# A change to a kernel

A Trainium2 kernel in Tile for eight cores. Each change is traced through the code before it is run; then its result is given, and at the end why.

## The inputs

From the reference program:

~~~python
kernel_name = 'mk_adaln_d1_jaxref_r4_da4f79'
~~~

The reference program's inputs, by name, type and shape, before any split over the cores:

~~~text
L0_attn_x: bfloat16 [4, 512, 512]
L0_attn_W_qkv: bfloat16 [1536, 512]
L0_attn_b_qkv: bfloat16 [1536]
L0_attn_W_out: bfloat16 [512, 512]
L0_attn_b_out: bfloat16 [512]
L0_ffn_Wg: bfloat16 [8, 512, 512]
L0_ffn_Wu: bfloat16 [8, 512, 512]
L0_ffn_Wd: bfloat16 [8, 512, 512]
L0_ffn_Ga: bfloat16 [2, 512, 64]
L0_ffn_Gb: bfloat16 [2, 64, 512]
L0_ffn_Ua: bfloat16 [2, 512, 64]
L0_ffn_Ub: bfloat16 [2, 64, 512]
L0_ffn_Da: bfloat16 [2, 512, 64]
L0_ffn_Db: bfloat16 [2, 64, 512]
L0_ffn_Wr: bfloat16 [512, 8]
L0_ffn_temperature: bfloat16 [1]
L0_c: bfloat16 [4, 512]
L0_wmod: bfloat16 [512, 3072]
~~~

## The kernel

This version passes the check below. Parts that the changes do not touch are left out, as marked.

~~~python
import math
import ml_dtypes
import numpy as np
from concourse import bass, mybir
from concourse.libnrt import get_dma_mask_from_physical, logical_to_physical_core_id, PhysicalAddress
F32 = mybir.dt.float32
BF = mybir.dt.bfloat16
F16 = mybir.dt.float16
ALU = mybir.AluOpType
# ... lines 10 to 15 stand in the diff
        "L0_c": (("core_a", "core_b"), None),
        "L0_attn_W_qkv": ("hbm", None),
        "L0_attn_b_qkv": ("hbm",),
    }
def _rank_pa(arm, r):
    base = arm.logical - arm.logical % 8
    phys = logical_to_physical_core_id(base + r, arm.node_id_4, trn_type="TRN2")
    return PhysicalAddress.from_phys(phys, node_id=arm.node_id_4)
def kernel(tc, ins, outs):
    nc = tc.nc
    out = outs[0]
    V, S, P, T = nc.vector, nc.scalar, nc.gpsimd, nc.tensor
    x = ins["L0_attn_x"]
    wq = ins["L0_attn_W_qkv"]
    bq = ins["L0_attn_b_qkv"]
    wo = ins["L0_attn_W_out"]
    bo = ins["L0_attn_b_out"]
    wmod = ins["L0_wmod"]
    cin = ins["L0_c"]
    pos = np.arange(512)[None, :]
    fr = 1.0 / 10000.0 ** (np.arange(0, 32, 2, dtype=np.float32) / 32)
    th = (fr.astype(np.float32)[:, None] * pos.astype(np.float32))
    cs, sn = np.cos(th), np.sin(th)
    cos32 = np.concatenate([cs, cs], 0)
    sin32 = np.concatenate([-sn, sn], 0)
    cosf = np.tile(cos32, (4, 1)).astype(np.float32)
    sinf = np.tile(sin32, (4, 1)).astype(np.float32)
    small = np.zeros((128, 16), np.float32)
    small[1::32, 0] = small[4::32, 0] = 1.0
    small[:, 1] = -0.5
    cf = np.concatenate([cosf, sinf, np.eye(128, dtype=np.float32), small], 1)
    cb = np.zeros((128, 656 + 96 + 256), np.float32)
    cb[:, 0:128] = np.eye(128)
    cb[:, 128:256] = np.where(np.arange(128)[None, :] > np.arange(128)[:, None], -30000.0, 0.0)
    cb[0::32, 256:384] = 1.0
# ... lines 51 to 57 stand in the diff
    dcf = nc.inline_tensor(cf, name="cf")
    dcb = nc.inline_tensor(cb.astype(ml_dtypes.bfloat16), name="cb")
    with tc.sbuf_pool(name="per", bufs=1) as per, tc.psum_pool(name="psA", bufs=2) as psA, \
            tc.psum_pool(name="psO", bufs=2) as psO, tc.psum_pool(name="psT", bufs=2) as psT, \
            tc.sbuf_pool(name="at2", bufs=1) as at2:
        wm25 = per.tile([128, 4, 4, 512], BF, name="wm25")
        halves = []
        def bank(dt=F32, shape=(512,)):
            n_ = 512 if dt == F32 else 1024
            if not halves or halves[0][0] != dt:
                halves.clear()
                t_ = psA.tile([128, 2, n_], dt, tag="a", name="bk")
                halves.extend([(dt, t_[:, 0, :]), (dt, t_[:, 1, :])])
            return halves.pop(0)[1]
        at = per
        at1_cm = tc.sbuf_pool(name="at1", bufs=1)
        at1 = at1_cm.__enter__()
        wk_cm = tc.sbuf_pool(name="wk1", bufs=2)
        wk = wk_cm.__enter__()
        xt = at1.tile([128, 4, 512], BF, name="xt")
        nc.sync.dma_start(out=xt[:], in_=x[0].rearrange("(t p) d -> p t d", p=128))
        ct = per.tile([128, 4], BF, name="ct")
        nc.scalar.dma_start(out=ct[:], in_=cin[0].rearrange("(k p) -> p k", p=128))
        wm01 = at1.tile([128, 4, 2, 512], BF, name="wm01")
        wmv = wmod.rearrange("(k p) (s c) -> p k s c", p=128, s=6)
        wqn = at1.tile([128, 6, 512], BF, name="wqn")
        nc.sync.dma_start(out=wqn[:], in_=wq.rearrange("(t p) d -> p t d", p=128))
        cbt = per.tile([128, 1008], BF, name="cbt")
        nc.scalar.dma_start(out=cbt[:], in_=dcb[:, :])
        nc.scalar.dma_start(out=wm01[:], in_=wmv[:, :, 0:2, :])
        cft = per.tile([128, 1024 + 128 + 16], F32, name="cft")
        nc.sync.dma_start(out=cft[:], in_=dcf[:, :])
        idht = per.tile([128, 128], F16, name="idht")
        nc.gpsimd.dma_start(out=idht[:], in_=dch[:, :])
        idh = idht[:]
        bqr = at1.tile([1, 768], BF, name="bqr")
        nc.scalar.dma_start(out=bqr[:], in_=bq.rearrange("(a n) -> a n", a=1))
        won = per.tile([128, 4, 512], BF, name="won")
        nc.sync.dma_start(out=won[:], in_=wo.rearrange("(t p) d -> p t d", p=128))
        nc.sync.dma_start(out=wm25[:], in_=wmv[:, :, 2:6, :])
        bor = per.tile([1, 512], BF, name="bor")
        nc.gpsimd.dma_start(out=bor[:], in_=bo.rearrange("(a n) -> a n", a=1))
        tmpb = per.tile([128, 1], BF, name="tmpb")
        nc.gpsimd.dma_start(out=tmpb[:], in_=ins["L0_ffn_temperature"].rearrange("(a n) -> a n", a=1).broadcast_to([128, 1]))
        wrt = per.tile([128, 4, 8], BF, name="wrt")
        nc.gpsimd.dma_start(out=wrt[:], in_=ins["L0_ffn_Wr"].rearrange("(k p) e -> p k e", p=128))
        pid = nc.sync.partition_id()
        xo = per.tile([128, 2, 512], BF, name="xo")
        nc.sync.dma_start(out=xo[:], in_=x[0, bass.ds((pid % 2) * 256, 256), :].rearrange("(i p) d -> p i d", p=128))
        ga_n = per.tile([128, 2, 4, 64], BF, name="ga_n")
# ... lines 108 to 122 stand in the diff
                t_ = pool.tile([128, 4, 512], BF, name=f"{n_}{e}")
                eng.dma_start(out=t_[:], in_=ins["L0_ffn_" + n_][e].rearrange("(k p) f -> p k f", p=128))
                wts[n_, e] = t_[:]
        load_w(0, per, nc.sync)
        load_w(1, per, nc.sync)
        cosf_t, sinf_t = cft[:, 0:512], cft[:, 512:1024]
        idf, sml = cft[:, 1024:1152], cft[:, 1152:1168]
        idb, msk, sel = cbt[:, 0:128], cbt[:, 128:256], cbt[:, 256:384]
        selR, bsel = cbt[:, 384:512], cbt[0:1, 512:528]
        ones1 = per.tile([1, 128], BF, name="ones1")
        V.memset(ones1[:], 1.0)
        modc = per.tile([128, 6, 4], F32, name="modc")
        woT = [wm25[:, 3, 0, :], wm25[:, 3, 1, :], wm25[:, 3, 2, :], wm25[:, 3, 3, :]]
        osend = [per.tile([128, 2, 2, 2, 128], BF, name=f"osend{g}") for g in range(2)]
        orecv = [per.tile([128, 2, 512], BF, name=f"orecv{g}") for g in range(2)]
        x1 = per.tile([128, 2, 512], F32, name="x1")
        gab = per.tile([128, 512], F32, name="gab")
        gbb = per.tile([128, 512], F32, name="gbb")
        ew = per.tile([128, 2, 8], F32, name="ew")
        if True:
            st6 = at1.tile([128, 4, 6], F32, name="st6")
            mv = at.tile([128, 4, 2], F32, name="mv")
            for t in range(4):
                V.bn_stats(st6[:, t, :], xt[:, t, :])
                V.bn_aggr(mv[:, t, :], st6[:, t, :])
            sg = at.tile([128, 4], F32, name="sg")
            S.activation(sg[:], ct[:], ACT.Tanh, scale=0.5)
            V.tensor_scalar(sg[:], sg[:], 0.5, 0.5, op0=ALU.mult, op1=ALU.add)
            sc = at.tile([128, 4], F32, name="sc")
            V.tensor_tensor(sc[:], sg[:], ct[:], op=ALU.mult)
            sc2 = at.tile([128, 4, 2], BF, name="sc2")
            V.tensor_copy(sc2[:, :, 0], sc[:])
            V.tensor_tensor(sc2[:, :, 1], sc[:], sc2[:, :, 0], op=ALU.subtract)
            def mods(lo, hi):
                wsrc, o_ = (wm01, 0) if lo == 0 else (wm25, 2)
                mp = psT.tile([128, 6, 4, 2], F32, tag="t", name="mp")
                for s_ in range(lo, hi):
                    for j in range(4):
                        for k in range(4):
                            T.matmul(mp[:, s_, j, :], wsrc[:, k, s_ - o_, j * 128:(j + 1) * 128], sc2[:, k, :], start=(k == 0), stop=(k == 3))
                mlo = at.tile([128, 6, 4], F32, name=f"mlo{lo}")
                S.activation(mlo[:, lo:hi], mp[:, lo:hi, :, 1], ACT.Copy)
                V.tensor_tensor(modc[:, lo:hi], mp[:, lo:hi, :, 0], mlo[:, lo:hi], op=ALU.add)
            wT = [at1.tile([128, 768], BF, name=f"wT{k}") for k in range(4)]
            for k in range(4):
                wp = bank(BF)[:, 0:768]
                for t in range(6):
                    T.transpose(wp[:, t * 128:(t + 1) * 128], wqn[:, t, k * 128:(k + 1) * 128], idb)
                (S.activation if k % 2 == 0 else (lambda o_, i_, f_: V.tensor_copy(o_, i_)))(wT[k][:].rearrange("p (t h i) -> p t h i", t=3, h=8), wp.rearrange("p (h t i) -> p t h i", t=3, h=8), ACT.Copy)
            bqv = bqr[:].rearrange("p (h t i) -> p t h i", t=3, h=8)
            mods(0, 2)
            ca1 = at.tile([128, 4], F32, name="ca1")
            V.tensor_scalar(ca1[:], modc[:, 1, :], 1.0, None, op0=ALU.add)
# ... lines 176 to 179 left out
            for src, o in ((ca1[:], 0), (modc[:, 0, :], 3)):
                sb_ = src.unsqueeze(2).broadcast_to([128, 4, 3])
                V.tensor_copy(c8h[:, :, o:o + 3], sb_)
                V.tensor_tensor(c8l[:, :, o:o + 3], sb_, c8h[:, :, o:o + 3], op=ALU.subtract)
            xsh = [at1.tile([128, 512], BF, name=f"xsh{k}") for k in range(4)]
            xsl = [at1.tile([128, 512], BF, name=f"xsl{k}") for k in range(4)]
            for k in range(4):
                xp = bank(BF)[:, 0:512]
                for t in range(4):
                    T.transpose(xp[:, t * 128:(t + 1) * 128], xt[:, t, k * 128:(k + 1) * 128], idb)
                S.activation(xsh[k][:], xp, ACT.Copy, scale=ca1[:, k:k + 1])
                V.scalar_tensor_tensor(xsl[k][:], xp, ca1[:, k:k + 1], xsh[k][:], op0=ALU.mult, op1=ALU.subtract)
            ve = at.tile([128, 4], F32, name="ve")
            V.tensor_scalar(ve[:], mv[:, :, 1], 1e-5, None, op0=ALU.add)
            rst = at.tile([128, 4], F32, name="rst")
            P.tensor_tensor(rst[:], ve[:], sml[:, 1:2].broadcast_to([128, 4]), op=ALU.pow)
            std = at.tile([128, 4], F32, name="std")
            V.tensor_tensor(std[:], ve[:], rst[:], op=ALU.mult)
            ngm = at.tile([128, 4], F32, name="ngm")
            V.tensor_scalar(ngm[:], mv[:, :, 0], -1.0, None, op0=ALU.mult)
            f8a = at1.tile([128, 4, 4, 32], BF, name="f8")
            P.memset(f8a[:], 0.0)
            f8 = f8a[:].rearrange("p t g c -> p t g c")[:, :, 0, :]
            for src, h0, h1, l0 in ((ngm, 0, 1, 2), (std, 3, 4, 5), (rst, 6, 6, 7)):
# ... lines 204 to 206 left out
                V.tensor_tensor(f8[:, :, l0], src[:], f8[:, :, h0], op=ALU.subtract)
            for g_ in range(1, 4):
                P.tensor_copy(f8a[:, :, g_, 0:8], f8a[:, :, 0, 0:8])
            r8p = psT.tile([128, 512], BF, tag="t", name="r8p")
            for t in range(4):
                T.transpose(r8p[:, t * 128:(t + 1) * 128], f8a[:, t].rearrange("p g c -> p (g c)"), idb)
            rows8 = at1.tile([128, 512], BF, name="rows8")
            S.activation(rows8[:], r8p[:], ACT.Copy)
            rp_ = psO.tile([128, 512], F32, tag="o", name="rp")
# ... lines 216 to 219 left out
            V.tensor_tensor(cosR[:], rp, cosf_t, op=ALU.mult)
            V.tensor_tensor(sinR[:], rp, sinf_t, op=ALU.mult)
            rowsC = at1.tile([128, 768], BF, name="rowsC")
            lv = sml[:, 0:1]
            lv2 = at.tile([128, 1], F32, name="lv2")
            V.tensor_scalar(lv2[:], lv, -2.0, 1.0, op0=ALU.mult, op1=ALU.add)
            for c0, c1 in ((0, 512), (512, 768)):
                up = psT.tile([128, 512], F32, tag="t", name="up")
                w_ = c1 - c0
                for c8, st_ in ((c8h, True), (c8l, False)):
                    for k in range(4):
                        T.matmul(up[32 * k:32 * k + 32, 0:w_], c8[:, k, :], wT[k][:, c0:c1], start=st_, stop=(not st_ and k > 0), skip_group_check=True, tile_position=(0, 32 * k))
                T.matmul(up[0:16, 0:w_], bsel, bqv[:, c0 // 256:c1 // 256], start=False, stop=True, skip_group_check=True)
                uh = wk.tile([128, 512], BF, name="uh")
                S.activation(uh[:, 0:w_], up[:, 0:w_], ACT.Copy)
                ut = wk.tile([128, 512], F32, tag="f2k", bufs=6, name="ut")
                V.tensor_scalar(ut[:, 0:w_], uh[:, 0:w_], lv2[:], None, op0=ALU.mult)
                V.scalar_tensor_tensor(rowsC[:, c0:c1], up[:, 0:w_], lv, ut[:, 0:w_], op0=ALU.mult, op1=ALU.add)
            swap = [(i + 16) % 32 for i in range(32)]
            qh, ql, kh, kl = {}, {}, {}, {}
            vt = at2.tile([128, 4, 8, 64], F16, name="vt")
            def proj(g, t_, dh, dl):
                pp = bank()
                hs = slice(t_ * 256 + g * 128, t_ * 256 + g * 128 + 128)
# ... lines 244 to 247 left out
                sh = wk.tile([128, 512], F32, tag="f2k", bufs=6, name="sh")
                V.stream_shuffle(sh[:], pp, swap)
                t1 = wk.tile([128, 512], F32, tag="f2k", bufs=6, name="t1")
                V.tensor_tensor(t1[:], pp, cosR[:], op=ALU.mult)
                t2 = wk.tile([128, 512], F32, tag="f2k", bufs=6, name="t2")
                P.tensor_tensor(t2[:], sh[:], sinR[:], op=ALU.mult)
                qr = wk.tile([128, 512], F32, tag="f2k", bufs=6, name="qr")
                P.tensor_tensor(qr[:], t1[:], t2[:], op=ALU.add)
                dh[g] = at2.tile([128, 512], BF, tag="qk", bufs=8, name=f"h{t_}{g}")
                dl[g] = at2.tile([128, 512], BF, tag="qk", bufs=8, name=f"l{t_}{g}")
                S.activation(dh[g][:], qr[:], ACT.Copy)
                V.tensor_tensor(dl[g][:], qr[:], dh[g][:], op=ALU.subtract)
            def projv(t):
                pp = bank()[:, 0:256]
                ts = slice(t * 128, (t + 1) * 128)
# ... lines 263 to 272 left out
            def st_score(u):
                g, ib, pr = order[u]
                n = (ib + 1) * 128
                isl = slice(ib * 128, n)
# ... lines 277 to 289 left out
            def st_exp(u):
# ... lines 291 to 293 left out
                d["pf"] = at2.tile([128, 2, 512], F16, tag="pf", bufs=4, name="pf")
                for q in range(2):
                    K(S.activation(d["pf"][:, q, 0:n], d["sp"][:, q, 0:n], ACT.Exp, bias=d["mx"][:, q:q + 1], scale=isc, accum_out=d["sm"][:, q:q + 1]))
            def st_norm(u):
                d = un[u]
                n = d["n"]
                d["pn"] = at2.tile([128, 2, 512], F16, tag="pn", bufs=4, name="pn")
                K(V.reciprocal(d["sm"][:], d["sm"][:]))
                for q in range(2):
                    K(V.tensor_scalar(d["pn"][:, q, 0:n], d["pf"][:, q, 0:n], d["sm"][:, q:q + 1], None, op0=ALU.mult))
            def st_tr(u):
                for q in range(2):
                    for jb in range(order[u][1] + 1):
                        K(T.transpose(tall[q][:, jb * 128:(jb + 1) * 128], un[u]["pn"][:, q, jb * 128:(jb + 1) * 128], idh))
            def st_ev(u, q):
                n = un[u]["n"]
                pt = at2.tile([128, 512], F16, tag="pt", bufs=4, name="pt")
                if q:
                    K(S.activation(pt[:, 0:n], tall[q][:, 0:n], ACT.Copy))
# ... lines 313 to 315 left out
            def st_av(u):
                g, ib, pr = order[u]
                op = oalls[g][:, ib * 128:ib * 128 + 128]
                for jb in range(ib + 1):
                    for hl in range(2):
                        for q in range(2):
                            p0 = 64 * pr + 32 * q
                            K(T.matmul(op[p0:p0 + 32, :], vt[:, jb, 4 * g + 2 * pr + q, 32 * hl:32 * hl + 32], un[u]["pt", q][:, jb * 128:(jb + 1) * 128],
                                       start=(jb == 0 and hl == 0), stop=(jb == ib and hl == 1), skip_group_check=True))
            def st_out(u, lo_):
                g, ib, pr = order[u]
                if pr:
                    op = oalls[g][:, ib * 128:ib * 128 + 128]
                    if not lo_:
                        K(S.activation(osend[g][:, ib // 2, 0, ib % 2, :], op, ACT.Copy))
                    else:
                        K(V.tensor_tensor(osend[g][:, ib // 2, 1, ib % 2, :], op, osend[g][:, ib // 2, 0, ib % 2, :], op=ALU.subtract))
                        if ib == 0:
                            exchange(g)
            def exchange(g):
                for arm in tc.SwitchCoreId([mybir.EngineType.Pool], n=512):
                    par = arm.logical % 2
                    for tgt in (0, 1):
                        pa = _rank_pa(arm, arm.logical % 8 - par + tgt)
                        mask = get_dma_mask_from_physical(arm.pa.phys, pa.phys)
                        cc.remote_dma(orecv[g][:, par, :], osend[g][:, tgt].rearrange("p a b c -> p (a b c)"),
                                      remote_sem=cc.sems[g], pid=pa.pnc, routing_id=pa.rid, dma_engine_mask=mask)
# ... lines 343 to 349 left out
            cm = tc.collective(replica_groups=GROUPS, shared_outs=[orecv[0][:], orecv[1][:]], sems=2)
            cc = cm.__enter__()
            wk_cm.__exit__(None, None, None)
            at1_cm.__exit__(None, None, None)
            late_cm = tc.sbuf_pool(name="late", bufs=1)
            late = late_cm.__enter__()
            wk_cm = tc.sbuf_pool(name="wk2", bufs=2)
            wk = wk_cm.__enter__()
            mods(2, 6)
            tall = [psT.tile([128, 512], F16, tag="t", name=f"tall{q}") for q in range(2)]
            oalls = [psO.tile([128, 512], F32, tag="o", name=f"oall{q}") for q in range(2)]
            nu = len(order)
            st_score(0)
            for n_ in range(nu + 3):
                if 0 <= n_ - 3 < nu:
                    st_out(n_ - 3, 0)
                if 0 <= n_ - 2 < nu:
                    st_tr(n_ - 2)
                if n_ < nu:
                    st_max(n_)
                if 0 <= n_ - 2 < nu:
                    st_ev(n_ - 2, 1)
                if n_ < nu:
                    st_exp(n_)
                if n_ + 1 < nu:
                    st_score(n_ + 1)
                if 0 <= n_ - 2 < nu:
                    st_ev(n_ - 2, 0)
                if 0 <= n_ - 1 < nu:
                    st_norm(n_ - 1)
                if 0 <= n_ - 3 < nu:
                    st_out(n_ - 3, 1)
                if 0 <= n_ - 2 < nu:
                    st_av(n_ - 2)
            for g in range(2):
                cc.wait_inc(cc.sems[g], 32, acquire=[orecv[g][:]])
            cm.__exit__(None, None, None)
            wts[("Wg", 6)], wts[("Wu", 6)], wts[("Wd", 6)] = (wm25[:].rearrange("p k s c -> p (k s c)")[:, 2048 * m_:2048 * m_ + 2048].rearrange("p (k f) -> p k f", k=4) for m_ in range(3))
            for e in (2, 3, 4, 5, 7):
                load_w(e, late, nc.sync)
            for n_ in ("Wg", "Wu", "Wd"):
                nc.sync.dma_start(out=wts[n_, 6], in_=ins["L0_ffn_" + n_][6].rearrange("(k p) f -> p k f", p=128))
            gcl = at.tile([128, 2, 4], F32, name="gcl")
            for i_, s_ in ((0, 2), (1, 5)):
                sgn = at.tile([128, 4], F32, name=f"sgn{i_}")
                V.tensor_scalar(sgn[:], modc[:, s_, :], 0.0, 2.0, op0=ALU.is_ge, op1=ALU.mult)
                V.tensor_scalar(sgn[:], sgn[:], -1.0, None, op0=ALU.add)
                ab = at.tile([128, 4], F32, name=f"ab{i_}")
                V.tensor_scalar(ab[:], modc[:, s_, :], -1.0, None, op0=ALU.mult)
                V.tensor_tensor(ab[:], ab[:], modc[:, s_, :], op=ALU.max)
                V.tensor_scalar(ab[:], ab[:], 0.25, None, op0=ALU.max)
                V.tensor_tensor(gcl[:, i_, :], ab[:], sgn[:], op=ALU.mult)
            onesf = at.tile([128, 128], F32, name="onesf")
            V.memset(onesf[:], 1.0)
            for i_, dst in ((0, gab), (1, gbb)):
                gp = bank()
                for k in range(4):
                    dg = wk.tile([128, 128], F32, name="dg")
                    V.tensor_scalar(dg[:], idf, gcl[:, i_, k:k + 1], None, op0=ALU.mult)
                    T.matmul(gp[:, k * 128:(k + 1) * 128], onesf[:], dg[:], start=True, stop=True)
                S.activation(dst[:], gp, ACT.Copy)
            for k in range(4):
                wp = bank(BF)[:, 0:512]
                for t in range(4):
                    T.transpose(wp[:, t * 128:(t + 1) * 128], won[:, t, k * 128:(k + 1) * 128], idb)
                S.activation(woT[k], wp, ACT.Copy)
            mv2 = at.tile([128, 2, 2], F32, name="mv2")
            ve2 = at.tile([128, 2], F32, name="ve2")
            rs2 = at.tile([128, 2], F32, name="rs2")
            cb1 = at.tile([128, 4], F32, name="cb1")
            V.tensor_scalar(cb1[:], modc[:, 4, :], 1.0, None, op0=ALU.add)
            it = at.tile([128, 1], F32, name="it")
            tc.keep_in_program_order(V.tensor_copy(it[:], tmpb[:]))
            V.reciprocal(it[:], it[:])
            wrf = at.tile([128, 4, 8], F32, name="wrf")
            V.tensor_tensor(wrf[:], wrt[:], cb1[:].unsqueeze(2).broadcast_to([128, 4, 8]), op=ALU.mult)
            wrh = at.tile([128, 4, 8], BF, name="wrh")
            V.tensor_copy(wrh[:], wrf[:])
            wrl = at.tile([128, 4, 8], BF, name="wrl")
            V.tensor_tensor(wrl[:], wrf[:], wrh[:], op=ALU.subtract)
            sbh = at.tile([128, 4, 128], BF, name="sbh")
            sbl = at.tile([128, 4, 128], BF, name="sbl")
            sb_ = modc[:, 3, :].unsqueeze(2).broadcast_to([128, 4, 128])
            P.tensor_copy(sbh[:], sb_)
            P.tensor_tensor(sbl[:], sb_, sbh[:], op=ALU.subtract)
            cp = psT.tile([128, 8], F32, tag="t", name="cp")
            for k in range(4):
                T.matmul(cp[:], sbh[:, k, :], wrt[:, k, :], start=(k == 0), stop=False)
                T.matmul(cp[:], sbl[:, k, :], wrt[:, k, :], start=False, stop=(k == 3))
            crow = at.tile([128, 8], F32, name="crow")
# ... lines 440 to 449 stand in the diff
                    T.matmul(pp, orecv[k % 2][:, k // 2, 256 + ib * 128:256 + ib * 128 + 128], woT[k], start=False, stop=False)
                T.matmul(pp, ones1[:], bor[:], start=False, stop=True)
                V.tensor_tensor(x1[:, ib, :], pp, gab[:], op=ALU.mult)
# ... lines 453 to 464 stand in the diff
                hh_ = at2.tile([128, 512], BF, tag="qk", bufs=8, name="lnh")
# ... lines 466 to 624 stand in the diff
~~~

## The check

Each version is built for the chip and then run in the instruction-level simulator with its race detector on. The run must end, and the outputs must be finite and agree with the reference within bounds. A version can fail by a data race, a semaphore race, a deadlock, NaN or inf, wrong values, a read of memory that it has not written, or a refusal by the build. The simulator fills memory that was never written with NaN and refuses most reads of bytes that still belong to an earlier tile. Tile gives a tile its slot at its first write; tiles of one tag take their slots in the order in which the code first writes them, while other ready work may be reordered; a deadlock over slots is found when the kernel is built.

## Change 1, to the kernel above

~~~diff
--- before.py
+++ after.py
@@ -10,6 +10,7 @@
 ACT = mybir.ActivationFunctionType
 AX = mybir.AxisListType
 GROUPS = [list(range(8))]
+CAP = 56
 def input_shard_spec():
     return {
         "L0_attn_x": (("core_a", "core_b"), None, None),
@@ -51,7 +52,7 @@
     cb[6:8, 384:512] = 1.0
     cb[0, 512 + 3:512 + 6] = 1.0
     cb[:, 528:656] = np.where(np.arange(128)[None, :] < np.arange(128)[:, None], -30000.0, 0.0)
-    cb[:, 656:752] = np.arange(1, 97)[None, :]
+    cb[:, 656:752] = np.where(np.arange(96) < CAP, np.arange(1, 97), 512)[None, :]
     cb[:, 752:880] = np.triu(np.ones((128, 128)))
     cb[:, 880:1008] = 1.0
     dch = nc.inline_tensor(np.eye(128, dtype=np.float16), name="ch")
@@ -108,15 +109,17 @@
         ua_n = per.tile([128, 2, 4, 64], BF, name="ua_n")
         da_n = per.tile([128, 2, 4, 64], BF, name="da_n")
         gub = per.tile([128, 2, 512], BF, name="gub")
-        db_t = per.tile([64, 2, 512], BF, name="db_t")
+        db_t = per.tile([128, 512], BF, name="db_t")
         for t_, n_ in ((ga_n, "Ga"), (ua_n, "Ua"), (da_n, "Da")):
             nc.sync.dma_start(out=t_[:], in_=ins["L0_ffn_" + n_].rearrange("e (k p) r -> p e k r", p=128))
-        for t_, n_ in ((gub[0:64], "Gb"), (gub[64:128], "Ub"), (db_t[:], "Db")):
+        for t_, n_ in ((gub[0:64], "Gb"), (gub[64:128], "Ub")):
             nc.sync.dma_start(out=t_, in_=ins["L0_ffn_" + n_].rearrange("e r f -> r e f"))
-        big = nc.dram_tensor("big", [8, 256, 512], BF)
+        nc.sync.dma_start(out=db_t[:], in_=ins["L0_ffn_Db"].rearrange("e r f -> (e r) f"))
+        bigs = [nc.dram_tensor(f"big{i}", [8, 128, 512], BF) for i in range(2)]
         zt = per.tile([128, 512], BF, name="zt")
         V.memset(zt[:], 0.0)
-        nc.sync.dma_start(out=big[:, :, :].rearrange("r (i p) d -> p (r i) d", p=128), in_=zt[:].unsqueeze(1).broadcast_to([128, 16, 512]))
+        for i in range(2):
+            nc.sync.dma_start(out=bigs[i][:, :, :].rearrange("r p d -> p r d"), in_=zt[:].unsqueeze(1).broadcast_to([128, 8, 512]))
         wts = {}
         def load_w(e, pool, eng):
             for n_ in ("Wg", "Wu", "Wd"):
@@ -440,10 +443,19 @@
             V.tensor_scalar(crow[:], cp[:], it[:], None, op0=ALU.mult)
             bab = at.tile([128, 1], F32, name="bab")
             V.memset(bab[:], 0.5 - 1.0 / math.e)
-            lnb = per.tile([128, 2, 512], BF, name="lnb")
-            lp = psT.tile([128, 2, 8], F32, tag="t", name="lp")
-            for ib in range(2):
-                isl = slice(ib * 128, ib * 128 + 128)
+            C = CAP
+            iot, tri, onb = cbt[:, 656:720], cbt[:, 752:880], cbt[:, 880:1008]
+            lo = 0.5 - math.log(4.0 / 3.0)
+            llo = math.log(lo / (1.0 - lo))
+            mids = []
+            for i_ in range(2):
+                m_ = at2.tile([128, 2, 4, 64], BF, name=f"mid{i_}")
+                P.memset(m_[:], 0.0)
+                mids.append(m_)
+            mas = at2.tile([128, 64], BF, name="mas")
+            P.memset(mas[:], 0.0)
+            st = {}
+            def front(ib):
                 pp = bank()
                 for k in (0, 2, 1, 3):
                     T.matmul(pp, orecv[k % 2][:, k // 2, ib * 128:ib * 128 + 128], woT[k], start=(k == 0), stop=False)
@@ -453,12 +465,14 @@
                 V.tensor_tensor(x1[:, ib, :], x1[:, ib, :], xo[:, ib, :], op=ALU.add)
                 s6 = wk.tile([128, 6], F32, name="s6")
                 V.bn_stats(s6[:], x1[:, ib, :])
-                V.bn_aggr(mv2[:, ib, :], s6[:])
-                V.tensor_scalar(ve2[:, ib:ib + 1], mv2[:, ib, 1:2], 1e-5, None, op0=ALU.add)
-                P.tensor_tensor(rs2[:, ib:ib + 1], ve2[:, ib:ib + 1], sml[:, 1:2], op=ALU.pow)
+                mv_ = wk.tile([128, 2], F32, name="mv_")
+                V.bn_aggr(mv_[:], s6[:])
+                ve_ = wk.tile([128, 1], F32, name="ve_")
+                V.tensor_scalar(ve_[:], mv_[:, 1:2], 1e-5, None, op0=ALU.add)
+                P.tensor_tensor(ve_[:], ve_[:], sml[:, 1:2], op=ALU.pow)
                 ln = at2.tile([128, 512], F32, tag="pf", bufs=4, name="ln")
-                V.tensor_scalar(ln[:], x1[:, ib, :], mv2[:, ib, 0:1], rs2[:, ib:ib + 1], op0=ALU.subtract, op1=ALU.mult)
-                S.activation(lnb[:, ib, :], ln[:], ACT.Copy)
+                V.tensor_scalar(ln[:], x1[:, ib, :], mv_[:, 0:1], ve_[:], op0=ALU.subtract, op1=ALU.mult)
+                lnb = at2.tile([128, 512], BF, tag="qk", bufs=8, name="lnb")
                 tp = bank()
                 for k in range(4):
                     T.transpose(tp[:, k * 128:(k + 1) * 128], ln[:, k * 128:(k + 1) * 128], idf)
@@ -466,159 +480,173 @@
                 S.activation(hh_[:], tp, ACT.Copy)
                 hl_ = at2.tile([128, 512], BF, tag="qk", bufs=8, name="lnl")
                 V.tensor_tensor(hl_[:], tp, hh_[:], op=ALU.subtract)
+                S.activation(lnb[:], ln[:], ACT.Copy)
+                lp = psT.tile([128, 8], F32, tag="t", name="lp")
                 for k in range(4):
                     ks = slice(k * 128, k * 128 + 128)
-                    T.matmul(lp[:, ib, :], hh_[:, ks], wrh[:, k, :], start=(k == 0 and ib == 0), stop=False, skip_group_check=True)
-                    T.matmul(lp[:, ib, :], hl_[:, ks], wrh[:, k, :], start=False, stop=False, skip_group_check=True)
-                    T.matmul(lp[:, ib, :], hh_[:, ks], wrl[:, k, :], start=False, stop=(k == 3), skip_group_check=True)
-            lg = at.tile([128, 2, 8], F32, name="lg")
-            V.scalar_tensor_tensor(lg[:], lp[:], it[:], crow[:].unsqueeze(1).broadcast_to([128, 2, 8]), op0=ALU.mult, op1=ALU.add)
-            lo = 0.5 - math.log(4.0 / 3.0)
-            llo = math.log(lo / (1.0 - lo))
-            dd = at.tile([128, 2, 8], F32, name="dd")
-            S.activation(dd[:], lg[:], ACT.Tanh, scale=0.5)
-            S.activation(dd[:], dd[:], ACT.Abs, scale=0.5, bias=bab[:])
-            wz = at.tile([128, 2, 8], F32, name="wz")
-            S.activation(wz[:], dd[:], ACT.Exp, scale=-10.0)
-            fb = at.tile([128, 2, 8], F32, name="fb")
-            S.activation(fb[:], dd[:], ACT.Exp, scale=-1.0 / 0.3)
-            zn = at.tile([128, 2, 8], F32, name="zn")
-            V.tensor_scalar(zn[:], lg[:], 0.0, None, op0=ALU.is_le)
-            V.scalar_tensor_tensor(zn[:], lg[:], llo, zn[:], op0=ALU.is_ge, op1=ALU.mult)
-            V.tensor_tensor(wz[:], wz[:], zn[:], op=ALU.mult)
-            ws = at.tile([128, 2], F32, name="ws")
-            V.reduce_sum(ws[:], wz[:], axis=AX.X)
-            nz = at.tile([128, 2], F32, name="nz")
-            V.tensor_scalar(nz[:], ws[:], 1e-8, None, op0=ALU.is_lt)
-            fr_ = at.tile([128, 2, 8], F32, name="fr_")
-            for ib in range(2):
-                m8 = wk.tile([128, 8], F32, name="m8")
-                V.max(m8[:], fb[:, ib, :])
+                    T.matmul(lp[:], hh_[:, ks], wrh[:, k, :], start=(k == 0), stop=False)
+                    T.matmul(lp[:], hh_[:, ks], wrl[:, k, :], start=False, stop=False)
+                for k in range(4):
+                    T.matmul(lp[:], hl_[:, k * 128:k * 128 + 128], wrh[:, k, :], start=False, stop=(k == 3))
+                def sm8(n_, dt=F32):
+                    return wk.tile([128, 8], dt, name=n_)
+                lg, dd, wz, fb, zn, fr_, m8 = (sm8(n_) for n_ in ("lg", "dd", "wz", "fb", "zn", "fr_", "m8"))
+                V.scalar_tensor_tensor(lg[:], lp[:], it[:], crow[:], op0=ALU.mult, op1=ALU.add)
+                S.activation(dd[:], lg[:], ACT.Tanh, scale=0.5)
+                S.activation(dd[:], dd[:], ACT.Abs, scale=0.5, bias=bab[:])
+                S.activation(wz[:], dd[:], ACT.Exp, scale=-10.0)
+                S.activation(fb[:], dd[:], ACT.Exp, scale=-1.0 / 0.3)
+                V.tensor_scalar(zn[:], lg[:], 0.0, None, op0=ALU.is_le)
+                V.scalar_tensor_tensor(zn[:], lg[:], llo, zn[:], op0=ALU.is_ge, op1=ALU.mult)
+                ws, nz, rs = (wk.tile([128, 1], F32, name=n_) for n_ in ("ws", "nz", "rs"))
+                V.tensor_tensor(wz[:], wz[:], zn[:], op=ALU.mult)
+                V.reduce_sum(ws[:], wz[:], axis=AX.X)
+                V.tensor_scalar(nz[:], ws[:], 1e-8, None, op0=ALU.is_lt)
+                V.max(m8[:], fb[:])
                 V.memset(m8[:, 2:8], -1.0)
-                V.match_replace(fr_[:, ib, :], m8[:], fb[:, ib, :], 0.0)
-            V.tensor_tensor(fb[:], fb[:], fr_[:], op=ALU.subtract)
-            for ib in range(2):
-                V.scalar_tensor_tensor(wz[:, ib, :], fb[:, ib, :], nz[:, ib:ib + 1], wz[:, ib, :], op0=ALU.mult, op1=ALU.add)
-            mk = at.tile([128, 2, 8], BF, name="mk")
-            V.tensor_scalar(mk[:], wz[:], 0.0, None, op0=ALU.is_gt)
-            iot, tri, onb = cbt[:, 656:752], cbt[:, 752:880], cbt[:, 880:1008]
-            pq = psT.tile([128, 3, 8], F32, tag="t", name="pq")
-            T.matmul(pq[:, 0, :], tri, mk[:, 0, :], start=True, stop=True, skip_group_check=True)
-            T.matmul(pq[:, 1, :], onb, mk[:, 0, :], start=False, stop=False, skip_group_check=True)
-            T.matmul(pq[:, 1, :], tri, mk[:, 1, :], start=False, stop=True, skip_group_check=True)
-            T.matmul(pq[:, 2, :], onb, mk[:, 0, :], start=False, stop=False, skip_group_check=True)
-            T.matmul(pq[:, 2, :], onb, mk[:, 1, :], start=False, stop=True, skip_group_check=True)
-            posm = at.tile([128, 2, 8], BF, name="posm")
-            V.tensor_tensor(posm[:], pq[:, 0:2, :], mk[:], op=ALU.mult)
-            cmx = at.tile([128, 1], F32, name="cmx")
-            V.reduce_max(cmx[:], pq[:, 2, :], axis=AX.X)
-            cmi = at.tile([128, 1], mybir.dt.int32, name="cmi")
-            V.tensor_copy(cmi[:], cmx[:])
-            V.reduce_sum(ws[:], wz[:], axis=AX.X)
-            V.tensor_scalar(ws[:], ws[:], 1e-8, None, op0=ALU.max)
-            V.reciprocal(ws[:], ws[:])
-            for ib in range(2):
-                V.tensor_scalar(ew[:, ib, :], wz[:, ib, :], ws[:, ib:ib + 1], 0.5, op0=ALU.mult, op1=ALU.mult)
-        C = 96
-        def ffn_round(rr):
-            if rr:
-                pr_ = at2.tile([128, 2, 8], BF, tag="pr_", name="pr_")
-                V.tensor_scalar(pr_[:], posm[:], float(-C * rr), None, op0=ALU.add)
-            else:
-                pr_ = posm
-            gm, gw = [], []
-            for ib in range(2):
-                g_ = at2.tile([128, 8, C], BF, tag="pn", bufs=4, name="gm")
-                V.tensor_tensor(g_[:], iot.unsqueeze(1).broadcast_to([128, 8, C]), pr_[:, ib, :].unsqueeze(2).broadcast_to([128, 8, C]), op=ALU.is_equal)
-                gm.append(g_)
-            for ib in range(2):
-                w_ = at2.tile([128, 8, C], BF, tag="pn", bufs=4, name="gw")
-                P.tensor_tensor(w_[:], gm[ib][:], ew[:, ib, :].unsqueeze(2).broadcast_to([128, 8, C]), op=ALU.mult)
-                gw.append(w_)
-            hg = at2.tile([128, 4, 8 * C], BF, tag="hg", name="hg")
-            for hf in range(2):
-                cs_ = slice(hf * 4 * C, hf * 4 * C + 4 * C)
+                V.match_replace(fr_[:], m8[:], fb[:], 0.0)
+                V.tensor_tensor(fb[:], fb[:], fr_[:], op=ALU.subtract)
+                V.scalar_tensor_tensor(wz[:], fb[:], nz[:], wz[:], op0=ALU.mult, op1=ALU.add)
+                mk = sm8("mk", BF)
+                V.tensor_scalar(mk[:], wz[:], 0.0, None, op0=ALU.is_gt)
+                pq = psT.tile([128, 2, 8], F32, tag="t", name="pq")
+                T.matmul(pq[:, 0, :], tri, mk[:], start=True, stop=True, skip_group_check=True)
+                T.matmul(pq[:, 1, :], onb, mk[:], start=False, stop=True, skip_group_check=True)
+                posm = at.tile([128, 8], BF, name=f"posm{ib}")
+                V.tensor_tensor(posm[:], pq[:, 0, :], mk[:], op=ALU.mult)
+                gm = gather_sel(posm)
+                cmx = wk.tile([128, 1], F32, name="cmx")
+                V.reduce_max(cmx[:], pq[:, 1, :], axis=AX.X)
+                cmi = at.tile([128, 1], mybir.dt.int32, name=f"cmi{ib}")
+                V.tensor_copy(cmi[:], cmx[:])
+                V.reduce_sum(rs[:], wz[:], axis=AX.X)
+                V.tensor_scalar(rs[:], rs[:], 1e-8, None, op0=ALU.max)
+                V.reciprocal(rs[:], rs[:])
+                V.tensor_scalar(ew[:, ib, :], wz[:], rs[:], 0.5, op0=ALU.mult, op1=ALU.mult)
+                st[ib] = dict(lnb=lnb, posm=posm, cmi=cmi)
+                st[ib].update(gather(ib, gm))
+            def gather_sel(ps_, x_=""):
+                gm = at2.tile([128, 8, 64], BF, tag=x_ + "gm", bufs=2 if x_ else 4, name="gm")
+                V.tensor_tensor(gm[:], iot.unsqueeze(1).broadcast_to([128, 8, 64]), ps_[:].unsqueeze(2).broadcast_to([128, 8, 64]), op=ALU.is_equal)
+                return gm
+            def gather(ib, gm, x_=""):
+                lnb = st[ib]["lnb"]
+                gw = at2.tile([128, 8, 64], BF, tag=x_ + "gm", bufs=2 if x_ else 4, name="gw")
+                P.tensor_tensor(gw[:], gm[:], ew[:, ib, :].unsqueeze(2).broadcast_to([128, 8, 64]), op=ALU.mult)
+                hg = at2.tile([128, 4, 8, C], BF, tag=x_ + "hg", bufs=1 if x_ else 2, name="hg")
                 for dt_ in range(4):
-                    gp = bank()[:, 0:4 * C]
-                    for ib in range(2):
-                        T.matmul(gp, lnb[:, ib, dt_ * 128:(dt_ + 1) * 128], gm[ib][:, 4 * hf:4 * hf + 4, :], start=(ib == 0), stop=(ib == 1))
+                    gp = bank()[:, 0:8 * C].rearrange("p (e c) -> p e c", e=8)
+                    T.matmul(gp, lnb[:, dt_ * 128:(dt_ + 1) * 128], gm[:, :, 0:C], start=True, stop=True)
                     if dt_ % 2:
-                        S.activation(hg[:, dt_, cs_], gp, ACT.Identity, scale=cb1[:, dt_:dt_ + 1], bias=modc[:, 3, dt_:dt_ + 1])
+                        S.activation(hg[:, dt_], gp, ACT.Identity, scale=cb1[:, dt_:dt_ + 1], bias=modc[:, 3, dt_:dt_ + 1])
                     else:
-                        V.tensor_scalar(hg[:, dt_, cs_], gp, cb1[:, dt_:dt_ + 1], modc[:, 3, dt_:dt_ + 1], op0=ALU.mult, op1=ALU.add)
-            gwt = []
-            for ib in range(2):
-                tp = psT.tile([128, 8, 128], BF, tag="t", name="gtp")
-                for e in range(8):
-                    T.transpose(tp[0:C, e, :], gw[ib][:, e, :], idb)
-                t_ = at2.tile([128, 8, 128], BF, tag="gwt", bufs=2, name="gwt")
-                S.activation(t_[0:C], tp[0:C], ACT.Copy)
-                gwt.append(t_)
-            acc = [psO.tile([128, 512], F32, tag="o", name=f"acc{ib}") for ib in range(2)]
-            eo = (2, 3, 4, 5, 7, 6, 0, 1)
-            for n_, e in enumerate(eo):
-                es = slice(e * C, e * C + C)
+                        V.tensor_scalar(hg[:, dt_], gp, cb1[:, dt_:dt_ + 1], modc[:, 3, dt_:dt_ + 1], op0=ALU.mult, op1=ALU.add)
+                tp = psT.tile([128, 512], BF, tag="t", name="gtp")
+                gwf = gw[:].rearrange("p e c -> p (e c)")
+                for q in range(4):
+                    T.transpose(tp[:, q * 128:(q + 1) * 128], gwf[:, q * 128:(q + 1) * 128], idb)
+                gwt = at2.tile([128, 512], BF, tag="xgwt" if x_ else "qk", bufs=1 if x_ else 8, name="gwt")
+                S.activation(gwt[:], tp[:], ACT.Copy)
+                return dict(hg=hg, gwt=gwt)
+            pairs = ((2, 3), (4, 5), (0, 1), (6, 7))
+            nmid = [0]
+            def ffn_pair(d, acc, n_, x_=""):
+                es = pairs[n_]
+                hg = d["hg"]
+                lora = es[0] < 2
                 gu = psA.tile([128, 2, 512], F32, tag="a", name="gu")
-                gv = [gu[:, h_, 0:4 * C].rearrange("p (f c) -> p f c", f=4) for h_ in range(2)]
-                if e < 2:
-                    xp_ = psT.tile([128, C], F32, tag="t", name="xa")
-                    for h_, an in ((0, ga_n), (1, ua_n)):
+                gv = [gu[:, h_, 0:8 * C].rearrange("p (e f c) -> p e f c", e=2, f=4) for h_ in range(2)]
+                if lora:
+                    xp_ = psT.tile([128, 2, C], F32, tag="t", name="xa")
+                    for i_, e in enumerate(es):
                         for k in range(4):
-                            T.matmul(xp_[64 * h_:64 * h_ + 64, :], an[:, e, k, :], hg[:, k, es], start=(k == 0), stop=(k == 3))
-                    xa = at2.tile([128, C], BF, tag="xa", bufs=2, name="xas")
+                            for h_, an in ((0, ga_n), (1, ua_n)):
+                                T.matmul(xp_[64 * h_:64 * h_ + 64, i_, :], an[:, e, k, :], hg[:, k, e, :], start=(k == 0), stop=(k == 3), skip_group_check=True)
+                    xa = at2.tile([128, 2, C], BF, tag=x_ + "xa", bufs=1, name="xas")
                     S.activation(xa[:], xp_[:], ACT.Copy)
                 for h_, n2 in ((0, "Wg"), (1, "Wu")):
-                    for f in range(4):
-                        for k in range(4):
-                            T.matmul(gv[h_][:, f, :], wts[n2, e][:, k, f * 128:(f + 1) * 128], hg[:, k, es], start=(f == 0 and k == 0), stop=(k == 3 and e >= 2), skip_group_check=True)
-                if e < 2:
-                    for f in range(4):
-                        for h_ in range(2):
-                            T.matmul(gv[h_][:, f, :], gub[64 * h_:64 * h_ + 64, e, f * 128:(f + 1) * 128], xa[64 * h_:64 * h_ + 64, :], start=False, stop=True, skip_group_check=True)
-                th_ = at2.tile([128, 4, C], F32, tag="pf", bufs=4, name="th_")
+                    for i_, e in enumerate(es):
+                        for f in range(4):
+                            for k in range(4):
+                                T.matmul(gv[h_][:, i_, f, :], wts[n2, e][:, k, f * 128:(f + 1) * 128], hg[:, k, e, :], start=(i_ == 0 and f == 0 and k == 0),
+                                         stop=(k == 3 and not lora), skip_group_check=True)
+                if lora:
+                    for i_, e in enumerate(es):
+                        for f in range(4):
+                            for h_ in range(2):
+                                T.matmul(gv[h_][:, i_, f, :], gub[64 * h_:64 * h_ + 64, e, f * 128:(f + 1) * 128], xa[64 * h_:64 * h_ + 64, i_, :], start=False, stop=True, skip_group_check=True)
+                th_ = at2.tile([128, 2, 4, C], F32, tag="xth" if x_ else "pf", bufs=1 if x_ else 4, name="th_")
                 S.activation(th_[:], gv[0], ACT.Tanh, scale=0.5)
                 V.scalar_tensor_tensor(th_[:], th_[:], 1.0, gv[0], op0=ALU.add, op1=ALU.mult)
-                mid = at2.tile([128, 4, C], BF, tag="qk", bufs=8, name="mid")
-                V.tensor_tensor(mid[:], th_[:], gv[1], op=ALU.mult)
+                mid = mids[nmid[0] % 2]
+                nmid[0] += 1
+                V.tensor_tensor(mid[:, :, :, 0:C], th_[:], gv[1], op=ALU.mult)
                 dp = psT.tile([128, 512], F32, tag="t", name="dp")
-                if e < 2:
+                if lora:
                     mp_ = psT.tile([128, C], F32, tag="t", name="ma")
                     for f in range(4):
-                        T.matmul(mp_[0:64, :], da_n[:, e, f, :], mid[:, f, :], start=(f == 0), stop=(f == 3))
-                    ma = at2.tile([64, C], BF, tag="ma", bufs=2, name="mas")
-                    S.activation(ma[:], mp_[0:64, :], ACT.Copy)
+                        for i_, e in enumerate(es):
+                            T.matmul(mp_[64 * i_:64 * i_ + 64, :], da_n[:, e, f, :], mid[:, i_, f, 0:C], start=(f == 0), stop=(f == 3), skip_group_check=True)
+                    S.activation(mas[:, 0:C], mp_[:], ACT.Copy)
                 for f in range(4):
-                    T.matmul(dp[0:C, :], mid[:, f, :], wts["Wd", e][:, f, :], start=(f == 0), stop=(f == 3 and e >= 2))
-                if e < 2:
-                    T.matmul(dp[0:C, :], ma[:], db_t[:, e, :], start=False, stop=True)
-                yd = at2.tile([128, 512], BF, tag="qk", bufs=8, name="yd")
-                S.activation(yd[0:C], dp[0:C, :], ACT.Copy)
-                for ib in range(2):
-                    T.matmul(acc[ib][:], gwt[ib][0:C, e, :], yd[0:C, :], start=(n_ == 0), stop=(n_ == 7), skip_group_check=True)
-            for ib in range(2):
+                    for i_, e in enumerate(es):
+                        T.matmul(dp[64 * i_:64 * i_ + 64, :], mid[:, i_, f, :], wts["Wd", e][:, f, :], start=(f == 0), stop=(f == 3 and not lora), skip_group_check=True)
+                if lora:
+                    for i_ in range(2):
+                        r_ = slice(64 * i_, 64 * i_ + 64)
+                        T.matmul(dp[r_, :], mas[r_, :], db_t[r_, :], start=False, stop=True, skip_group_check=True)
+                yd = at2.tile([128, 512], BF, tag="xyd" if x_ else "qk", bufs=1 if x_ else 8, name="yd")
+                S.activation(yd[:], dp[:], ACT.Copy)
+                q = es[0] // 2
+                T.matmul(acc[:], d["gwt"][:, q * 128:(q + 1) * 128], yd[:], start=(n_ == 0), stop=(n_ == 3))
+            def extra(ib, rr, acc):
+                ps_ = at2.tile([128, 8], BF, tag="psx", bufs=1, name="psx")
+                V.tensor_scalar(ps_[:], st[ib]["posm"][:], float(-C * rr), None, op0=ALU.add)
+                halves.clear()
+                d = gather(ib, gather_sel(ps_, "x"), "x")
+                for n_ in range(4):
+                    ffn_pair(d, acc, n_, "x")
+                halves.clear()
+                ya = at2.tile([128, 512], F32, tag="xth", bufs=1, name="yax")
+                V.tensor_tensor(ya[:], acc[:], gbb[:], op=ALU.mult)
+                V.tensor_tensor(x1[:, ib, :], ya[:], x1[:, ib, :], op=ALU.add)
+            def overflow(ib):
+                cnt = nc.values_load(st[ib]["cmi"][0:1, 0:1], min_val=0, max_val=128)
+                with tc.If(cnt > C):
+                    accx = psO.tile([128, 512], F32, tag="o", name="accx")
+                    extra(ib, 1, accx)
+                    with tc.If(cnt > 2 * C):
+                        extra(ib, 2, accx)
+            def finish(ib, acc):
                 ya = at2.tile([128, 512], F32, tag="pf", bufs=4, name="ya")
-                V.tensor_tensor(ya[:], acc[ib][:], gbb[:], op=ALU.mult)
-                V.tensor_tensor(x1[:, ib, :], ya[:], x1[:, ib, :], op=ALU.add)
-        ffn_round(0)
-        cnt = nc.values_load(cmi[0:1, 0:1], min_val=0, max_val=256)
-        with tc.If(cnt > C):
-            ffn_round(1)
-            with tc.If(cnt > 2 * C):
-                ffn_round(2)
-        y = osend[0][:].rearrange("p a b c d -> p (a b c d)")
-        for ib in range(2):
-            S.activation(y[:, ib * 512:(ib + 1) * 512], x1[:, ib, :], ACT.Copy)
-        with tc.collective(replica_groups=GROUPS, shared_outs=[big[:, :, :]], sems=1, stream="out") as cc:
-            for arm in tc.SwitchCoreId([mybir.EngineType.Pool], n=512):
-                r = arm.logical % 8
-                pa = _rank_pa(arm, 0)
-                mask = get_dma_mask_from_physical(arm.pa.phys, pa.phys)
-                cc.remote_dma(big[r, :, :].rearrange("(i p) d -> p i d", p=128), y.rearrange("p (i d) -> p i d", i=2), remote_sem=cc.sems[0], pid=pa.pnc, routing_id=pa.rid, dma_engine_mask=mask)
-                if r == 0:
-                    tot = 0
-                    for s_ in range(8):
-                        tot += bin(get_dma_mask_from_physical(_rank_pa(arm, s_).phys, pa.phys)).count("1")
-                    cc.wait_inc(cc.sems[0], tot, acquire=[big[:, :, :]])
-        nc.sync.dma_start(out=out.rearrange("b s d -> (b s d)").rearrange("(a n) -> a n", a=16), in_=big[:, :, :].rearrange("r t d -> (r t d)").rearrange("(a n) -> a n", a=16))
+                V.tensor_tensor(ya[:], acc[:], gbb[:], op=ALU.mult)
+                y = at2.tile([128, 512], BF, tag="qk", bufs=8, name="y")
+                V.tensor_tensor(y[:], ya[:], x1[:, ib, :], op=ALU.add)
+                with tc.collective(replica_groups=GROUPS, shared_outs=[bigs[ib][:, :, :]], sems=1, stream=f"out{ib}") as cc:
+                    for arm in tc.SwitchCoreId([mybir.EngineType.Pool], n=512):
+                        r = arm.logical % 8
+                        pa = _rank_pa(arm, 0)
+                        mask = get_dma_mask_from_physical(arm.pa.phys, pa.phys)
+                        cc.remote_dma(bigs[ib][r, :, :], y[:], remote_sem=cc.sems[0], pid=pa.pnc, routing_id=pa.rid, dma_engine_mask=mask)
+                        if r == 0:
+                            tot = 0
+                            for s_ in range(8):
+                                tot += bin(get_dma_mask_from_physical(_rank_pa(arm, s_).phys, pa.phys)).count("1")
+                            cc.wait_inc(cc.sems[0], tot, acquire=[bigs[ib][:, :, :]])
+                ov = out.rearrange("b s d -> (b s d)").rearrange("(r i n) -> i r n", r=8, i=2)
+                nc.sync.dma_start(out=ov[ib].rearrange("r (a n) -> r a n", a=4), in_=bigs[ib][:, :, :].rearrange("r t d -> r (t d)").rearrange("r (a n) -> r a n", a=4))
+            front(0)
+            front(1)
+            overflow(0)
+            acc0 = psO.tile([128, 512], F32, tag="o", name="acc0")
+            for n_ in range(3):
+                ffn_pair(st[0], acc0, n_)
+            overflow(1)
+            ffn_pair(st[0], acc0, 3)
+            finish(0, acc0)
+            acc1 = psO.tile([128, 512], F32, tag="o", name="acc1")
+            for n_ in range(4):
+                ffn_pair(st[1], acc1, n_)
+            finish(1, acc1)
         wk_cm.__exit__(None, None, None)
         late_cm.__exit__(None, None, None)
~~~

### Trace

1. Inventory, in diff order.
- `CAP = 56`; cb columns 656:752 become 1..56, then 512.
- `db_t` goes from [64,2,512] to [128,512]. `big` becomes two DRAM tensors `bigs[i]` [8,128,512], each zeroed from `zt`.
- `lnb` moves from `per` to tag "qk". New: `mids` (2 x [128,2,4,64]), `mas`, and `front(ib)`, which takes one 128-token block through routing and gather.
- Routing becomes per-block [128,8] tiles in `wk` (bufs=2), with `lp`, `pq` and `gtp` in psT.
- FFN runs on expert pairs, with rows 64*i_+c in `dp` and `gwt`, and rows 64*i_+r in `mp_`. Tags are "gm", "hg", and x-prefixed ones for overflow.
- `overflow(ib)` has two nested Ifs; `finish(ib)` has one collective per block, stream `out{ib}`.

2. Constants. `iot = cbt[:, 656:720]` has 64 columns: 1..56, then eight of 512. All are exact in bf16. `posm` is an inclusive count (triu: k<=m) times the mask, so 0..128, also exact. Round 0 takes 1..56; round 1 subtracts 56 and takes 57..112; round 2 takes 113..168. With 128 tokens per block, three rounds cover the worst case. Unselected tokens are 0, -56 or -112 and match nothing; 512 never matches either, so `gm` and `gw` are zero in columns 56..63.

3. `pq`: `start=True` on column group 0 clears the bank's bits in all four quadrants. Group 1 with `start=False` then finds clear bits and overwrites, as the Trainium skill's PSUM page states. `cmx` reads group 1, the total per expert. This is sound.

4. Is `ew` written before `gw` reads it? `gather_sel(posm)` comes early, but `gather(ib, gm)` is called after `V.tensor_scalar(ew[:, ib, :], ...)`. `st[ib] = dict(lnb=...)` also precedes it. `lnb` is written by `S.activation(lnb[:], ln[:], ACT.Copy)` before the gather. Both names are filled.

5. PSUM halves. Before the fronts, four `bank(BF)` calls follow a dtype switch: two tiles, nothing left over. `front` calls `bank()` for pp and tp plus four times in gather: 6 calls, 3 tiles, none left over. `extra` makes 4 calls between clears. So no half-used psA tile is held while `gu` cycles through the 2 slots.

6. Gather shapes: `gp` has 8*56=448 fp32, 1792 B, inside one bank. The moving operand `gm[:, :, 0:C]` is [128,8,56]. `hg[:, dt_]` is [128,8,56], and all of it is written over dt_=0..3. `gtp` is 4 transposes of 128x128 bf16, 1 KiB. Row 64*i_+c of block q is expert 2q+i_. Pairs (2,3),(4,5),(0,1),(6,7) give q=1,2,0,3. The mapping matches.

7. `gu` groups: each bank h_ has one start at i_=0,f=0,k=0. The last columns (i_=1,f=3) are 392:448, first written with clear bits and accumulated for k=1..3. The lora matmuls add afterwards: row tile 0 goes to bank 0 and row tile 64 to bank 1, separate banks.

8. `xp_`: for e=0 at k=0, h_=0 clears quadrants 0-1 and h_=1 clears quadrants 2-3; both then accumulate. For e=1 the start clears only bits, and e=0's finished columns keep their data. For `dp`, i_=0 starts in quadrants 0-1 and i_=1 in 2-3, so interleaving over f is harmless. `mp_` follows the same layout.

9. Could padding rows be NaN? `dp[64*i_:64*i_+64]` uses `mid[:, i_, f, :]`, all 64 columns. Columns 56..63 come only from `P.memset(m_[:], 0.0)`; V writes `0:C`. `mas[:, 0:C]` is written and 56:64 is memset. Hence `yd` rows 56..63 and 120..127 are zero, and `gwt` is zero there too.

10. The two matmuls `T.matmul(dp[r_, :], mas[r_, :], db_t[r_, :])` use row tiles 0 and 64 into one bank. Is that a bank collision? The Trainium skill's PSUM page measured the error for different row tiles in one bank x quadrant; here the outputs are quadrants 0-1 and 2-3. The vendor's wording quoted there forbids the whole bank, so some doubt remains. The measured form is not met. `db_t` rows 64e+r agree with `mas` rows 64i_+r.

11. Slots. psT: `mp_` is first written before `dp` and is freed by the `mas` copy; two slots suffice. psO: `acc0` stays open over `overflow(1)` and `accx` takes the other slot; `accx` ends before `acc1`. qk (8): lnb0, gwt0, lnb1, gwt1 persist, plus hh/hl, or yd/y: at most 6 or so. gm (4): exactly gm0, gw0, gm1, gw1. hg: 2. xgm: 2, both live. xth: `th_` is consumed before the next `th_`, and before `yax`. No circular wait appears. `lnb` is last read inside an If, yet in the code later qk writes come after that block, and it keeps its slot until that read.

12. Space, visible tiles. per: wm25 16384, cbt 2016, cft 4672, expert weights 0 and 1 24576, and the rest, about 83 to 88 KB. late: 15 x 4096 = 61440. at2: vt 4096, qk 8192, pf 8192, pn 8192, pt 4096, mids 2048, mas 128, gm 4096, hg 7168, xgm 2048, xhg 3584, xgwt 1024, xyd 1024, xth 2048, xa twice 448, psx 32: 56416. wk2 about 2 KB. The sum is about 203 to 208 KB against about 212,800 B. Some attention tiles are in left-out lines, so the total cannot be closed exactly, but nothing shown exceeds the limit.

13. Update of x1: `extra` adds into `x1[:, ib, :]` before `finish(ib)` reads it, for both blocks. `finish` computes `ya + x1` into y. `gbb` is ready. The 0.5 stays in `ew`.

14. Output: `bigs[ib][r]` receives y [128,512]. `out` is split as (r i n) with n=65536: 8*2*65536 = 1048576, so core r, block i matches the old `(i p)` layout. `tot` still sums mask bits over 8 senders, each sending one DMA per collective with its own semaphore object. The zero fill of `bigs` precedes the collective that shares it. `y` now sits in a rotating slot, but the send is a tracked read of the tile. `cc` is local to `finish`, so `exchange` is unaffected.

15. Operand rules: P touches only SBUF (`gw`, `ve_`, memsets). V takes one PSUM input each time (`th_` with gv[0] or gv[1]). Patterns have three free dims at most. All V inputs start at partition 0. `mv2`, `ve2`, `rs2` are left unused and need no slot.

16. Weighing: no certain fault was found. The riskiest access is the padded `mid[:, i_, f, :]` read, closed by `P.memset(m_[:], 0.0)` with writes limited to `0:C`. Next are the same-bank row tiles of `dp`, separated by quadrant, and the thin SBUF margin. The forecast is that the version passes.

Verdict before the run: it passes the check (chance of passing: 77 in 100).

### Result

The version passed the check.

## Why change 1 passed

A near version deadlocked:

~~~text
concourse.bass_interp.DeadlockException: Deadlock detected!
Tile accx_4784 (needed by I-4759, BassTileConditionalBlock from kernel.py::616) is waiting for a slot of tag 'o' of pool 'psO' (bufs=2); only 1 of that tag's slots is held (by acc0_4454), but this control-flow block can't start until as many are free as its body uses.
If the tiles on a line above must be live at the same time, raise bufs= for their tag or give some of them another tag.
Core 0, ins I-5560, InstMatmult from kernel.py::571 deadlocked waiting for instruction I-5076, InstMatmult from kernel.py::571 to start in instruction I-5560
[cut]
~~~

From that version to this one:

~~~diff
--- before.py
+++ after.py
@@ -549,5 +549,5 @@
                 S.activation(gwt[:], tp[:], ACT.Copy)
                 return dict(hg=hg, gwt=gwt)
-            pairs = ((2, 3), (4, 5), (0, 1), (7, 6))
+            pairs = ((2, 3), (4, 5), (0, 1), (6, 7))
             nmid = [0]
             def ffn_pair(d, acc, n_, x_=""):
@@ -598,12 +598,11 @@
                 yd = at2.tile([128, 512], BF, tag="xyd" if x_ else "qk", bufs=1 if x_ else 8, name="yd")
                 S.activation(yd[:], dp[:], ACT.Copy)
-                q = es[0] // 2 if es != (7, 6) else 3
+                q = es[0] // 2
                 T.matmul(acc[:], d["gwt"][:, q * 128:(q + 1) * 128], yd[:], start=(n_ == 0), stop=(n_ == 3))
-            def extra(ib, rr):
+            def extra(ib, rr, acc):
                 ps_ = at2.tile([128, 8], BF, tag="psx", bufs=1, name="psx")
                 V.tensor_scalar(ps_[:], st[ib]["posm"][:], float(-C * rr), None, op0=ALU.add)
                 halves.clear()
                 d = gather(ib, gather_sel(ps_, "x"), "x")
-                acc = psO.tile([128, 512], F32, tag="o", name="accx")
                 for n_ in range(4):
                     ffn_pair(d, acc, n_, "x")
@@ -615,7 +614,8 @@
                 cnt = nc.values_load(st[ib]["cmi"][0:1, 0:1], min_val=0, max_val=128)
                 with tc.If(cnt > C):
-                    extra(ib, 1)
+                    accx = psO.tile([128, 512], F32, tag="o", name="accx")
+                    extra(ib, 1, accx)
                     with tc.If(cnt > 2 * C):
-                        extra(ib, 2)
+                        extra(ib, 2, accx)
             def finish(ib, acc):
                 ya = at2.tile([128, 512], F32, tag="pf", bufs=4, name="ya")
~~~

The tightest place is tag `"o"` of `psO`, with two slots. `acc0` is first written by `ffn_pair(st[0], acc0, 0)` and read by `finish(0, acc0)`, so it holds one slot across all of `overflow(1)`. In the passing version that conditional allocates one tile, `accx`, before `extra(ib, 1, accx)`. The nested `extra(ib, 2, accx)` reuses it: `yax` has already been formed from it, and `start=(n_ == 0)` restarts the sum. One slot is held and one is needed, so the block can start.

In the near version, `extra` itself ran `acc = psO.tile(... name="accx")`. The outer body of `with tc.If(cnt > C)` therefore contained two `accx` tiles, one of them in the nested If. The message states the deciding rule: the block "can't start until as many are free as its body uses". It reports one slot held, by `acc0`, so two could not be free. `acc0` could not be released either, because its fourth pair and `finish` come after the block. `overflow(0)` precedes `acc0`, so no accumulator held a slot there. The `pairs` and `q` edits touch no slot, so they have no part in the deadlock, but they mend a second fault in values. With `(7, 6)` rows 0..63 of `yd` belong to expert 7, while the same rows of `gwt` block 3 hold the weights of expert 6, and the other half is swapped likewise.

The trace in hindsight. The forecast was right. Step 11 decided it: `acc0` stays open over `overflow(1)` and `accx` takes the other slot, 1+1 of 2. It did not state that a conditional needs, free at entry, slots for the tiles that its whole body, nested If included, first writes (at most `bufs` of a tag), nor that both overflow rounds share one tile. Step 12's sums of visible tiles are right for at2 (56416 bytes) and late (61440), but it rested on left-out lines for its total; the result settles that the space fits. The doubt in step 10 about `dp` row tiles in one bank stays open for the chip: the outputs are in different quadrants, the measured error was in one bank and quadrant, and the vendor's quoted wording is broader.

To carry over. When an accumulator stays live across a Tile conditional, count the tiles of its tag that the whole body, nested Ifs included, first writes, and check that this many slots are free when the block starts. The need cannot exceed `bufs`: the passing body writes many tiles of tag `"t"` through two slots, but no outside tile holds one of them for its whole length.
